# Issue order and timing of the row-max score matmuls on TensorE in the attention phase

A Trainium2 kernel in raw Bass, reviewed for correctness before it was run.

## The reference

~~~python
import numpy as np
import jax
import jax.numpy as jnp
def _softmax(x, axis=-1):
    return jax.nn.softmax(x, axis=axis)
def _gelu(x):
    return jax.nn.gelu(x, approximate=True)
def _silu(x):
    return jax.nn.silu(x)
def _sigmoid(x):
    return jax.nn.sigmoid(x)
def _layernorm(x, axis=-1, eps=1e-05):
    m = jnp.mean(x, axis=axis, keepdims=True)
    v = jnp.var(x, axis=axis, keepdims=True)
    return (x - m) / jnp.sqrt(v + eps)
def _scatter_add(tgt, idx, src, axis=0):
    return tgt.at[idx].add(src)
def _segment_sum(src, seg, n):
    return jax.ops.segment_sum(src, seg, n)
kernel_name = 'mk_recurrent_d1_jaxref_r8_89405d'
def setup_inputs(seed: int=0):
    np.random.seed(seed)
    _w = jnp.asarray
    def _L0_attn_setup():
        import jax, jax.numpy as jnp
        import numpy as np
        D = 128
        H = 16
        DH = D // H
        key = jax.random.key(seed)
        ks = jax.random.split(key, 7)
        s = 0.02
        return {'z': jax.random.normal(ks[0], (8, 128, D), dtype=jnp.float32), 'ln_w': jnp.ones((D,), dtype=jnp.float32), 'ln_b': jnp.zeros((D,), dtype=jnp.float32), 'W_qkv': jax.random.normal(ks[1], (D, 3 * D), dtype=jnp.float32) * s, 'b_qkv': jnp.zeros((3 * D,), dtype=jnp.float32), 'W_proj': jax.random.normal(ks[2], (D, D), dtype=jnp.float32) * s, 'b_proj': jnp.zeros((D,), dtype=jnp.float32)}
    _L0_attn_in = _L0_attn_setup()
    def _L0_ffn_setup():
        import jax, jax.numpy as jnp
        import numpy as np
        from jax import lax
        D = 128
        H = 512
        E = 8
        TOPK = 2
        key = jax.random.key(seed)
        ks = jax.random.split(key, 7)
        s = 0.02
        return {'x': jax.random.normal(ks[0], (2, 256, D), dtype=jnp.float32), 'W1': jax.random.normal(ks[1], (E, D, H), dtype=jnp.float32) * s, 'b1': jnp.zeros((E, H), dtype=jnp.float32), 'W2': jax.random.normal(ks[2], (E, H, D), dtype=jnp.float32) * s, 'b2': jnp.zeros((E, D), dtype=jnp.float32), 'Wr': jax.random.normal(ks[3], (D, E), dtype=jnp.float32) * s, 'br': jnp.zeros((E,), dtype=jnp.float32)}
    _L0_ffn_in = _L0_ffn_setup()
    _d = {'L0_attn_z': _L0_attn_in['z'], 'L0_attn_ln_w': _L0_attn_in['ln_w'], 'L0_attn_ln_b': _L0_attn_in['ln_b'], 'L0_attn_W_qkv': _L0_attn_in['W_qkv'], 'L0_attn_b_qkv': _L0_attn_in['b_qkv'], 'L0_attn_W_proj': _L0_attn_in['W_proj'], 'L0_attn_b_proj': _L0_attn_in['b_proj'], 'L0_ffn_W1': _L0_ffn_in['W1'], 'L0_ffn_b1': _L0_ffn_in['b1'], 'L0_ffn_W2': _L0_ffn_in['W2'], 'L0_ffn_b2': _L0_ffn_in['b2'], 'L0_ffn_Wr': _L0_ffn_in['Wr'], 'L0_ffn_br': _L0_ffn_in['br']}
    _x0 = _d['L0_attn_z']
    _d['L0_attn_z'] = jax.random.normal(jax.random.fold_in(jax.random.key(seed), 1), (4, 1024, 128), dtype=_x0.dtype)
    del _x0
    return _d
def reference(L0_attn_z, L0_attn_ln_w, L0_attn_ln_b, L0_attn_W_qkv, L0_attn_b_qkv, L0_attn_W_proj, L0_attn_b_proj, L0_ffn_W1, L0_ffn_b1, L0_ffn_W2, L0_ffn_b2, L0_ffn_Wr, L0_ffn_br):
    def _L0_attn_ref(z, ln_w, ln_b, W_qkv, b_qkv, W_proj, b_proj):
        import jax, jax.numpy as jnp
        import numpy as np
        D = 128
        H = 16
        DH = D // H
        b, n, d = z.shape
        mu = jnp.mean(z, axis=-1, keepdims=True)
        var = jnp.var(z, axis=-1, keepdims=True)
        zn = (z - mu) / jnp.sqrt(var + 1e-05) * ln_w + ln_b
        qkv = (zn @ W_qkv + b_qkv).reshape(b, n, 3, H, DH)
        q = qkv[:, :, 0].transpose(0, 2, 1, 3)
        k = qkv[:, :, 1].transpose(0, 2, 1, 3)
        v = qkv[:, :, 2].transpose(0, 2, 1, 3)
        scale = 1.0 / jnp.sqrt(jnp.asarray(DH, dtype=z.dtype))
        scores = jnp.einsum('bhqd,bhkd->bhqk', q, k) * scale
        attn = jax.nn.softmax(scores, axis=-1)
        msa = jnp.einsum('bhqk,bhkd->bhqd', attn, v)
        msa_cat = msa.transpose(0, 2, 1, 3).reshape(b, n, d)
        out = msa_cat @ W_proj + b_proj
        return z + out
    def _L0_ffn_ref(x, W1, b1, W2, b2, Wr, br):
        import jax, jax.numpy as jnp
        import numpy as np
        from jax import lax
        D = 128
        H = 512
        E = 8
        TOPK = 2
        B, S, _ = x.shape
        xf = x.reshape(-1, D)
        logits = xf @ Wr + br
        topv, _ = lax.top_k(logits, TOPK)
        thresh = topv[:, TOPK - 1:TOPK]
        masked = jnp.where(logits >= thresh, logits, -jnp.inf)
        weights = jax.nn.softmax(masked, axis=-1)
        h = jax.nn.gelu(jnp.einsum('td,edh->eth', xf, W1) + b1[:, None, :], approximate=False)
        expert_out = jnp.einsum('eth,ehd->etd', h, W2) + b2[:, None, :]
        out = jnp.einsum('etd,te->td', expert_out, weights)
        return out.reshape(B, S, D)
    x = L0_attn_z
    xn = _layernorm(x, axis=-1)
    s = _L0_attn_ref(xn, L0_attn_ln_w, L0_attn_ln_b, L0_attn_W_qkv, L0_attn_b_qkv, L0_attn_W_proj, L0_attn_b_proj)
    g = _silu(_L0_ffn_ref(xn, L0_ffn_W1, L0_ffn_b1, L0_ffn_W2, L0_ffn_b2, L0_ffn_Wr, L0_ffn_br))
    x = x + s * g
    return x
_drawn_inputs = setup_inputs
def setup_inputs(seed=0):
    import zlib
    import numpy as np
    out = dict(_drawn_inputs(seed))
    spreads = {'L0_attn_ln_w': (1.0, 0.6),
     'L0_attn_ln_b': (0.0, 0.8),
     'L0_attn_b_qkv': (0.0, 0.8),
     'L0_attn_b_proj': (0.0, 0.8),
     'L0_ffn_b1': (0.0, 0.8),
     'L0_ffn_b2': (0.0, 0.1),
     'L0_ffn_br': (0.0, 0.1)}
    factors = {'L0_attn_W_qkv': 8.0, 'L0_attn_W_proj': 8.0, 'L0_ffn_W1': 2.961, 'L0_ffn_W2': 2.671}
    for name, (base, spread) in spreads.items():
        noise = np.random.default_rng([zlib.crc32(name.encode()), seed]).standard_normal(out[name].shape)
        drawn = base * np.exp(spread * noise) if base else spread * noise
        out[name] = jnp.asarray(drawn.astype(out[name].dtype))
    for name, factor in factors.items():
        out[name] = (out[name] * factor).astype(out[name].dtype)
    return out
~~~

## The kernel before

This version passed the check below.

Parts that the change does not touch are left out, as marked.

~~~python
from contextlib import ExitStack
import concourse.bass as bass
from concourse import mybir
ALU = mybir.AluOpType
ACT = mybir.ActivationFunctionType
AX = mybir.AxisListType
F32 = mybir.dt.float32
F32R = mybir.dt.float32r
BF16 = mybir.dt.bfloat16
I32 = mybir.dt.int32
P = 128
TG = 512
TT = TG // P
PARTS = 3
SLOTS = 6
Q_PARTS = (0, 1, 2, 0, 1, 0)
K_PARTS = (0, 1, 0, 1, 0, 2)
HALF = 64
VC = 32
EPS = 1e-5
class Chain:
    def __init__(self, eng, sem):
# ... lines 23 to 37 left out
def attention_and_experts(nc, x, ln_w, ln_b, w_qkv, b_qkv, w_proj, b_proj, w1, b1, w2, b2, w_r, b_r, out):
    B, N, D = x.shape
    E, _, HID = w1.shape
    H = 16
    DH = D // H
    SCALE = float(DH) ** -0.5
    NG = B * N // TG
    HC = HID // P
    HT = E * HC
    KT = N // P
    NT = N // P
    RAW = 8
    RAW_V = 6
    LAG = 8
    PAIRS = B * H // 2
    PB = H // 2
    QROWS = DH * SLOTS
    SROWS = QROWS + PARTS
    VR = DH + 1
    PR = 4
    MXR = 3
    SC = HID // P - 1
    HS = E * SC
    HR = 4
    FR = 3
    WBR = 4
    assert D == P and N % TG == 0 and N // TG == 2 and HID % P == 0 and SROWS <= HALF
    x_g = x.rearrange("b (g t p) d -> (b g) p t d", p=P, t=TT)
    out_g = out.rearrange("b (g t p) d -> (b g) p t d", p=P, t=TT)
    q_dram = nc.dram_tensor("q_rows_dram", (B, D, SLOTS, N), BF16, kind="Internal").ap()
    k_dram = nc.dram_tensor("k_rows_dram", (B, D, SLOTS, N), BF16, kind="Internal").ap()
    w_dram = nc.dram_tensor("expert_w_dram", (NG, TT, E, P), F32, kind="Internal").ap()
    r_dram = nc.dram_tensor("rden_dram", (PAIRS, 2 * 2, TG), F32, kind="Internal").ap()
    m_dram = nc.dram_tensor("neg_max_dram", (PAIRS, 2, VC // NT, N), BF16, kind="Internal").ap()
    with ExitStack() as ctx:
        def sb(name, shape, dt=F32, c=ctx):
            return c.enter_context(nc.sbuf_tensor(name, shape, dt))
        def sem(name):
            return ctx.enter_context(nc.semaphore(name))
        xh = sb("xn_t_hi", [P, NG, TG], F32R)
        xl = sb("xn_t_lo", [P, NG, TG], F32R)
        ffn = sb("ffn_t", [P, NG, TG])
        v_sb = sb("v_sb", [P, B * KT, H, VR])
        q_s = sb("q_stack", [P, 2, N], BF16)
        k_s = sb("k_stack", [P, 2, N], BF16)
        q_m = sb("q_max_stack", [P, 2, N], BF16)
        k_m = sb("k_max_stack", [P, 2, 2, N], BF16)
        ident = sb("ident", [P, P])
        cols = sb("cols", [P, 64])
        mx = sb("neg_max_half", [P, MXR, 2, 2 * NT])
        nm = sb("neg_max_rest", [P, 2, 2, NT])
        nmp = sb("neg_max_parts", [P, 2, 2, VC // NT, NT], BF16)
        nmT = sb("neg_max_t", [P, 2, 2 * VC], BF16)
        ffn_ctx = ExitStack()
        fs = lambda name, shape, dt=F32: sb(name, shape, dt, ffn_ctx)
        w1h = fs("w1_hi", [P, E, HID], F32R)
        w1l = fs("w1_lo", [P, E, HID], F32R)
        w2h = fs("w2_hi", [P, E, SC * D], F32R)
        w2l = fs("w2_lo", [P, E, SC * D], F32R)
        w2f = fs("w2_full", [P, E, D])
        wbc = fs("expert_w_bc", [P, WBR, TG])
        hh = fs("h_hi", [P, HR, TG], F32R)
        hl = fs("h_lo", [P, HR, TG], F32R)
        h32 = fs("h_split", [P, FR, TG])
        hf = fs("h_full", [P, 2, TG])
        prod = fs("prod", [P, 2, TG])
        acc = fs("acc", [P, TG])
        xz = fs("xz", [P, TT, D])
        xnT = fs("xn_t", [P, TG])
        znT = fs("zn_t", [P, TG])
        qkf = fs("qk_full", [P, 2, TG])
        qkp = fs("qk_parts", [P, 2, PARTS, TG], BF16)
        wqkv_sb = fs("wqkv_sb", [P, 3 * D])
        wr_sb = fs("wr_sb", [P, E])
        bv_bc = fs("bv_bc", [P, D])
        br_bc = fs("br_bc", [P, E])
        st1 = fs("bn_parts", [P, TT, 6])
        mv = fs("mean_var", [P, TT, 2])
        nwt = fs("newton", [P, 7, TT])
        lg = fs("logits", [P, TT, E])
        top = fs("top8", [P, TT, 8])
        rt = fs("router", [P, 6, TT, E])
        rs = fs("router_sum", [P, 2, TT])
        wT = xnT[0:TT * E, 0:P]
        gt = qkf[:, 0, :]
        rows = acc[0:48, 0:P]
        ffn_ctx.close()
        w_raw = ffn
        v_raw = v_sb[:, KT:, :, :].rearrange("p t h r -> p (t h r)")
        att_ctx = ExitStack()
        ats = lambda name, shape, dt=F32: sb(name, shape, dt, att_ctx)
        p_sb = ats("p_ring", [P, PR, 2, 2, TG])
        wp_sb = ats("wp_sb", [P, D])
        o_sb = ats("o_sb", [P, 2, TG])
        heads = ats("heads_t", [P, NG, TG])
        rden_t = ats("rden_t", [P, 2, 2, TG])
        den = ats("den", [P, 2, 2 * 2 * TG // P])
        rden = ats("rden", [P, 2, 2 * 2 * TG // P])
        wp_last = ats("wp_last", [2 * DH, D])
        rden_last = ats("rden_last", [P, 2, 2, TT])
        msa = ats("msa", [P, 2, TT, 2 * DH])
        msaT = ats("msa_t", [2 * DH, 2, TG])
        y = ats("y", [P, NG, TG])
        x_out = ats("x_out", [P, NG, TT, D])
        att_ctx.close()
        psum = ctx.enter_context(nc.psum_tensor("psum", [P, 8 * TG], F32))
        bank = [psum[:, i * TG:(i + 1) * TG] for i in range(8)]
        b5, b6, b7 = bank[5], bank[4], bank[7]
        scores_bank = [psum[:, 2 * i * TG:(2 * i + 2) * TG] for i in range(2)]
        o_bank = bank[4]
        early_bank = [bank[6], bank[7]]
        MAXES = [(p, t, c) for p in range(PAIRS) for t in range(NT) for c in range(2)]
        EARLY_PAIRS = 9
        EARLY = EARLY_PAIRS * 4 * NT + 2 * NT
        BLOCKS = PAIRS * KT
        MAX_FROM = 2
        TRIO = 3
        ALL_SINGLES = [m + (hh,) for m in MAXES for hh in (1, 0)]
        SINGLES = ALL_SINGLES[EARLY:]
        def block_units(n):
            first = TRIO * (n - MAX_FROM)
            if first < 0:
                return (), ()
            at = [min(len(SINGLES), first + k) for k in (0, 2, 3)]
            return range(at[0], at[1]), range(at[1], at[2])
        def done_block(p):
            return MAX_FROM + (4 * NT * (p + 1) - EARLY - 1) // TRIO
        min_at = {done_block(p) + 1: p for p in range(EARLY_PAIRS, PAIRS)}
        turn_at = {done_block(p) + 3: p for p in range(EARLY_PAIRS, PAIRS)}
        def mx_at(u):
            p, t, c, hh = SINGLES[u]
            return ((p % MXR) * 2 + c) * 2 * NT + hh * NT + t
        def max_bank(u):
            if u % TRIO == TRIO - 1:
                return bank[7]
            beside = u + 1 if u % TRIO == 0 else u - 1
            return bank[6 if beside < len(SINGLES) and mx_at(u) > mx_at(beside) else 5]
        ENDS_FROM = BLOCKS - 2 * KT + 3
        EARLY_AT = [HT + 4 + (7 * m) // 10 for m in range(EARLY)]
        EARLY_DONE = [EARLY_AT[(p + 1) * 4 * NT - 1] for p in range(EARLY_PAIRS)]
        EARLY_MIN = [d + 2 for d in EARLY_DONE]
        EARLY_TURN = [d + 7 for d in EARLY_DONE]
        def maxes_of(p):
            return (p + 1) * 4 * NT
        C_B1, C_B2 = 0, HT
        C_LNW, C_LNB, C_BQ, C_BK, C_BP = (HT + E + i for i in range(5))
        NROW = HT + E + 5
        BESIDE = NG - NG // B
        def col(i):
            return cols[:, i:i + 1]
        sems = {}
        def S(name):
            if name not in sems:
                sems[name] = sem("s_" + name)
            return sems[name]
        s_wbc = [sem(f"s_wbc{e}") for e in range(E)]
        def wait(eng, name, it, per, k):
            if isinstance(it, int):
                if it * per + k > 0:
                    eng.wait_ge(S(name), it * per + k)
            else:
                eng.wait_ge(S(name), it * per + k)
        def raw_slot(n):
            return n if n < RAW + RAW_V else n - RAW - RAW_V
        def raw(n):
            k = raw_slot(n)
            return w_raw[:, k, :] if k < RAW else v_raw[:, (k - RAW) * TG:(k - RAW + 1) * TG]
        def weights_lo(eng, n):
            e = n // 2
            hi, lo = ((w1h, w1l), (w2h, w2l))[n % 2]
            eng.wait_ge(S("w_hi"), n + 1)
            w = HID if n % 2 == 0 else SC * D
            eng.tensor_tensor(lo[:, e, :], raw(n)[:, 0:w], hi[:, e, :].bitcast(F32), ALU.subtract)\
                .then_inc(S("w_lo"), 1)
        def G(t, g):
            return t[:, g, :] if isinstance(g, int) else t[:, bass.ds(g, 1), :].rearrange("p a t -> p (a t)")
        def project_bank(g):
            return bank[5 + 2 * (g % 2)]
        def y_bank(g):
            return bank[2 if g == NG - 1 else 6]
        def split(i):
            return i % HC < SC
        def nth(i):
            return (i // HC) * SC + min(i % HC, SC)
        def by_vector(i):
            return i % HC == 0
        def hl_done(eng, g, i):
            if i < 0:
                g, i = g - 1, i + HT
            if g < 0:
                return
            if by_vector(i):
                eng.wait_ge(S("hl_v"), g * E + i // HC + 1)
            else:
                eng.wait_ge(S("hl_p"), (g * E + i // HC) * (SC - 1) + i % HC)
        def gelu_done(eng, g, i):
            if i < 0:
                g, i = g - 1, i + HT
            if g < 0:
                return
            if split(i):
                eng.wait_ge(S("h32"), g * HS + nth(i) + 1)
            else:
                eng.wait_ge(S("hf"), g * E + i // HC + 1)
        def chunk(j):
            return (j // SC) * HC + j % SC
        block = ctx.enter_context(nc.Block())
        AHEAD = {13: 0, 14: 1, 17: 2, 22: 3}
        AHEAD_V = {15: 0, 16: 1, 20: 2, 22: 3}
        def prepare_first(pre, experts, extra=None, ahead=AHEAD):
            run_slots(range(HT), (pre(0), 0), (extra or {}, 0),
                      ({at: experts(0).get(k, []) for at, k in ahead.items()}, 0))
        def expert_phase(experts, pre, first=None, extra=None, foremost=None):
            full = range(HT)
            extra = extra or {}
            for g in range(NG):
                now = {k: steps for k, steps in experts(g).items() if g or k not in AHEAD.values()}
                plans = [(foremost or {}, g * HT)]
                plans.append((first or {}, 0) if g == 0 else (experts(g - 1), HT))
                plans.append((extra, g * HT))
                if g + 1 < NG:
                    plans.append((pre(g + 1), 0))
                plans.append((now, 0))
                run_slots(full, *plans)
            run_slots(range(LAG), (foremost or {}, NG * HT), (experts(NG - 1), HT), (extra, NG * HT))
        QP_ST = 6 * 16
        def sp_weight(sp, n):
# ... lines 265 to 355 left out
        def sp_score_rows(sp, p):
            if p > 1:
                sp.wait_ge(S("S"), 2 * KT * (p - 1))
            sp_rows(sp, p, q_s, k_s, "st")
        @block.sync
        def _(sp):
# ... lines 362 to 418 left out
            for n in range(BLOCKS):
                p, kt = divmod(n, KT)
                if kt == 1 and 1 <= p < PAIRS - 1:
                    sp_score_rows(sp, p + 1)
                if n in turn_at:
                    sp_store_max(sp, turn_at[n])
                if kt == 4 and 1 <= p < PAIRS - 1:
                    sp_load_max(sp, p + 1)
                for q in range(EARLY_PAIRS, PAIRS):
                    if n == done_block(q) and q + 2 < PAIRS:
                        sp_max_rows(sp, q + 2)
                if p > 0 and kt == 2:
                    sp_heads(sp, p - 1)
                if p > 0 and kt == (7 if p < PAIRS - 1 else 6):
                    sp_rden_out(sp, p - 1)
                if p > 1 and kt == 1:
                    sp_rden_in(sp, p - 2)
                if p == PAIRS - 1 and kt == 7:
                    sp_rden_in(sp, p - 1)
            for g in range(NG):
# ... lines 439 to 447 left out
        def _(pool):
# ... lines 449 to 505 left out
            def experts(g):
# ... lines 507 to 524 left out
                for i in range(HT):
                    if split(i) and not by_vector(i):
                        plan.setdefault(i, []).append(low_h(i))
                return plan
# ... lines 529 to 536 left out
            def normalise_heads(b):
# ... lines 538 to 542 left out
                for a in range(2):
                    g = 2 * b + a
                    pool.tensor_tensor(heads[rows, g, :], heads[rows, g, :], rden_t[rows, b % 2, a, :], ALU.mult)\
                        .then_inc(S("hn"), 1)
            beside = {EARLY_MIN[p] + 1: [lambda p=p: neg_parts(p)] for p in range(EARLY_PAIRS)}
            for n in range(6):
                beside[4 * n + 3] = [lambda n=n: max_padding(n)]
            beside[30] = [value_ones]
            prepare_first(pre, experts, {11: [padding]})
# ... lines 552 to 565 left out
        def _(act):
# ... lines 567 to 578 left out
            def pre(g):
# ... lines 580 to 592 left out
                def z_t():
                    if isinstance(g, int) and g == 0:
                        act.wait_ge(S("cols"), 1)
                    wait(act, "t2", g, 1, 1)
# ... lines 597 to 605 left out
                def qk(w):
                    def step():
                        wait(act, ("q", "k")[w], g, 1, 1)
                        wait(act, "qp", g, 2, w - 1)
                        if w == 0 and g > 1:
                            act.wait_ge(S("gated"), g - 1)
                        bk, bias = ((b5, C_BQ), (b6, C_BK))[w]
# ... lines 613 to 652 left out
            def hi(ns):
                return [lambda n=n: weights_hi(n) for n in ns]
            pieces = {}
            for n in range(6, 2 * E):
                at = 1 + 2 * (n - 6)
                pieces[at] = [lambda n=n: weights_hi(n, 0)]
                pieces[at + 1] = [lambda n=n: weights_hi(n, 1)]
            prepare_first(pre, experts, {9: hi(range(2)), 12: hi(range(2, 4)), 24: hi(range(4, 6))})
            expert_phase(experts, pre, first=pieces)
            def o_copy(p):
                act.wait_ge(S("PV"), KT * (p + 1))
                if p > 1:
                    act.wait_ge(S(f"o_st{p % 2}"), 64 * (p // 2))
                    act.wait_ge(S(f"den{p % 2}"), 16 * (p // 2))
                act.activation(o_sb[:, p % 2, :], o_bank[:, :], ACT.Copy).then_inc(S("oe"), 1)
            for n in range(BLOCKS):
                p, kt = divmod(n, KT)
                for a in range(2):
                    s = 2 * n + a
                    if a == 0 and n >= PR:
                        act.wait_ge(S("PV"), n - PR + 1)
                    act.wait_ge(S("S"), s + 1)
                    act.activation(p_sb[:, n % PR, a, :, :].rearrange("p h t -> p (h t)"), scores_bank[s % 2],
                                   ACT.Exp, scale=SCALE).then_inc(S("P"), 1)
                if kt == 1 and p > 0:
                    o_copy(p - 1)
            o_copy(PAIRS - 1)
# ... lines 680 to 683 left out
        def _(pe):
# ... lines 685 to 705 left out
                        m = pe.matmul(b5[:, t * E:(t + 1) * E], xnT[:, t * P:(t + 1) * P], wr_sb[:, :],
                                      start=True, stop=True)
                    m.then_inc(S("lg"), 1)
                def qk():
                    wait(pe, "znT", g, 1, 1)
                    wait(pe, "dlt", g, 1, 1)
                    if g == 0:
                        pe.wait_ge(S("wqkv"), 16)
                    pe.matmul(b5[:, :], wqkv_sb[:, 0:D], znT[:, :], start=True, stop=True).then_inc(S("q"), 1)
                    pe.matmul(b6[:, :], wqkv_sb[:, D:2 * D], znT[:, :], start=True, stop=True).then_inc(S("k"), 1)
                def w_t():
                    wait(pe, "w", g, 1, 1)
                    wait(pe, "qf", g, 1, 1)
                    pe.transpose(b5[0:TT * E, 0:P], rt[:, 5, :, :].rearrange("p t e -> p (t e)"), ident[:, :])\
                        .then_inc(S("wt"), 1)
                def v():
                    wait(pe, "kf", g, 1, 1)
                    for t in range(TT):
                        m = pe.matmul(b6[:, t * P:(t + 1) * P], znT[:, t * P:(t + 1) * P], wqkv_sb[:, 2 * D:3 * D],
                                      start=True, stop=True)
                    m.then_inc(S("v"), 1)
                return {9: [t1], 12: [logits], 15: [t2], 18: [qk], 21 if g else 26: [w_t], 25: [v]}
            def experts(g):
                def up(i):
                    def step():
                        if i == 0:
                            wait(pe, "xl", g, 1, 1)
                        if isinstance(g, int) and g == 0 and i % HC == 0:
                            n = 2 * (i // HC) + 2
                            pe.wait_ge(S("w_lo"), n)
                        gelu_done(pe, g, i - 2)
                        e, c = i // HC, i % HC
                        o = bank[i % 2][:, :]
                        ws = slice(c * P, (c + 1) * P)
                        pe.matmul(o, w1l[:, e, ws], G(xh, g), start=True, stop=False)
                        pe.matmul(o, w1h[:, e, ws], G(xh, g), start=False, stop=False)
                        pe.matmul(o, w1h[:, e, ws], G(xl, g), start=False, stop=True).then_inc(S("h"), 1)
                    return step
                def down(i):
                    def step():
                        e, c = i // HC, i % HC
                        if c == 0:
                            wait(pe, "stt", g, E, e - 1)
                        o = bank[2 + e % 2][:, :]
                        ws = slice(c * D, (c + 1) * D)
                        if not split(i):
                            wait(pe, "hf", g, E, e + 1)
                            if isinstance(g, int) and g == 0 and e == 0:
                                pe.wait_ge(S("w2f"), 16)
                            pe.matmul(o, w2f[:, e, :], hf[:, e % 2, :], start=False, stop=True).then_inc(S("m2"), 1)
                            return
                        j = nth(i)
                        at = (g * HS + j) % HR
                        wait(pe, "hh", g, HS, j + 1)
                        pe.matmul(o, w2l[:, e, ws], hh[:, at, :], start=(c == 0), stop=False)
                        pe.matmul(o, w2h[:, e, ws], hh[:, at, :], start=False, stop=False)
                        hl_done(pe, g, i)
                        pe.matmul(o, w2h[:, e, ws], hl[:, at, :], start=False, stop=False).then_inc(S("m2"), 1)
                    return step
                plan = {i: [up(i)] for i in range(HT)}
                for i in range(HT):
                    plan.setdefault(i + 3, []).append(down(i))
                return plan
            def early_scores(m):
                p, t, c, hh = ALL_SINGLES[m]
                if (t, c, hh) == (0, 0, 1):
                    pe.wait_ge(S(f"mst{p % 2}"), 64 * (p // 2 + 1))
                if m > 1:
                    pe.wait_ge(S("R"), m - 1)
                pe.matmul(early_bank[m % 2][:, :], q_m[:, p % 2, t * P:(t + 1) * P],
                          k_m[:, p % 2, hh, c * TG:(c + 1) * TG], start=True, stop=True).then_inc(S("M"), 1)
            def max_scores(u):
                p, t, c, hh = SINGLES[u]
                if (t, c, hh) == (0, 0, 1):
                    pe.wait_ge(S(f"mst{p % 2}"), 64 * (p // 2 + 1))
                if u == 0:
                    pe.wait_ge(S("R"), EARLY)
                    pe.wait_ge(S("vd"), NG)
                elif u >= TRIO and u % TRIO != 1:
                    pe.wait_ge(S("R"), EARLY + u - (1 if u % TRIO == 0 else 2))
                rows = slice(HALF * hh, HALF * hh + QROWS)
                pe.matmul(max_bank(u)[:, :], q_m[rows, p % 2, t * P:(t + 1) * P],
                          k_m[rows, p % 2, hh, c * TG:(c + 1) * TG], start=True, stop=True).then_inc(S("M"), 1)
            beside = {}
            for m in range(EARLY):
                beside.setdefault(EARLY_AT[m], []).append(lambda m=m: early_scores(m))
            prepare_first(pre, experts)
            expert_phase(experts, pre, extra=beside)
            def scores(s, singles):
                n, a = divmod(s, 2)
                p, kt = divmod(n, KT)
                slot = p % 2
                if s > 1:
                    pe.wait_ge(S("P"), s - 1)
                if (kt, a) == (0, 0):
                    pe.wait_ge(S(f"st{slot}"), 64 * (p // 2 + 1))
                    pe.wait_ge(S(f"m_ld{slot}"), 32 * (p // 2 + 1))
                for hh in range(2):
                    rows = slice(HALF * hh, HALF * hh + SROWS)
                    i = pe.matmul(scores_bank[s % 2][:, hh * TG:(hh + 1) * TG], k_s[rows, slot, kt * P:(kt + 1) * P],
                                  q_s[rows, slot, a * TG:(a + 1) * TG], start=True, stop=True)
                i.then_inc(S("S"), 1)
                for u in singles:
                    max_scores(u)
            def pv(n):
                p, kt = divmod(n, KT)
                b = p // PB
                pe.wait_ge(S("P"), 2 * n + 2)
                if n == 0:
                    pe.wait_ge(S("v_ones"), 1)
                if kt == 0:
                    if p > 0:
                        pe.wait_ge(S("oe"), p)
                    else:
                        pe.wait_ge(S("o_zero"), 1)
                for hh in range(2):
                    for a in range(2):
                        at = VC * (2 * hh + a)
                        i = pe.matmul(o_bank[at:at + VR, :], v_sb[:, b * KT + kt, 2 * (p % PB) + hh, :],
                                      p_sb[:, n % PR, a, hh, :], start=(kt == 0), stop=(kt == KT - 1),
                                      skip_group_check=True)
                i.then_inc(S("PV"), 1)
            def last_out():
                pe.wait_ge(S("oe"), PAIRS)
                for j in range(TT):
                    i = pe.transpose(o_bank[:, j * P:(j + 1) * P], o_sb[:, (PAIRS - 1) % 2, j * P:(j + 1) * P],
                                     ident[:, :])
                i.then_inc(S("ot"), 1)
            def last_turn(a):
                pe.wait_ge(S("od"), 1)
                pe.wait_ge(S("P"), 2 * BLOCKS)
                for j in range(TT):
                    m = pe.transpose(bank[a][0:2 * DH, j * P:(j + 1) * P], msa[:, a, j, :], ident[:, :])
                m.then_inc(S("tm"), 1)
            def project(g):
                if g == 0:
                    pe.wait_ge(S("wp"), 32)
                    pe.wait_ge(S("R"), EARLY + len(SINGLES))
                wait(pe, "hn", 0, 0, g + 1)
                wait(pe, "y", 0, 0, g - 1)
                rows = slice(0, D) if g < BESIDE else slice(0, D - 2 * DH)
                i = pe.matmul(project_bank(g)[:, :], wp_sb[rows, :], heads[rows, g, :], start=True, stop=g < BESIDE)
                if g < BESIDE:
                    i.then_inc(S("tp"), 1)
            def project_last(g):
                pe.wait_ge(S("tmc_a" if g == BESIDE else "tmc"), 1)
                pe.matmul(project_bank(g)[:, :], wp_last[:, :], msaT[:, g - BESIDE, :], start=False, stop=True)\
                    .then_inc(S("tp"), 1)
            def y_turn(g):
                wait(pe, "yg", 0, 0, g + 1)
                if g < NG - 1:
                    wait(pe, "ty", 0, 0, g)
                for t in range(TT):
                    m = pe.transpose(y_bank(g)[:, t * P:(t + 1) * P], y[:, g, t * P:(t + 1) * P], ident[:, :])
                m.then_inc(S("tt"), 1)
            ends = {}
            for g in range(BESIDE):
                ends.setdefault(4 * g, []).append(lambda g=g: project(g))
                ends.setdefault(4 * g + 2, []).append(lambda g=g: y_turn(g))
            pe.wait_ge(S("h32"), NG * HS)
            pe.wait_ge(S("hf"), NG * E)
            for n in range(BLOCKS):
                p, kt = divmod(n, KT)
                halves = block_units(n)
                at = 2 * (n - ENDS_FROM)
                scores(2 * n, halves[0])
                for step in ends.get(at, []):
                    step()
                if n == 0:
                    pe.wait_ge(S("stt"), NG * E)
                scores(2 * n + 1, halves[1])
                if n > 1:
                    pv(n - 2)
                for step in ends.get(at + 1, []):
                    step()
            pv(BLOCKS - 2)
            pv(BLOCKS - 1)
            for at in range(2 * (BLOCKS - ENDS_FROM), 4 * BESIDE + 1):
                for step in ends.get(at, []):
                    step()
            last_out()
            for g in range(BESIDE, NG):
                project(g)
            for a in range(2):
                last_turn(a)
            for step in (project_last, y_turn):
                for g in range(BESIDE, NG):
                    step(g)
        @block.vector
        def _(dve):
            ch = Chain(dve, S("dve_own"))
            def spread(t0, t1):
                def step():
                    for t in range(t0, t1):
                        i = dve.bn_stats(st1[:, t, :], xz[:, t, :])
                    ch.mark(i)
                return step
            def pre(g):
                def moments():
                    ch.sync()
                    wait(dve, "nwt", g, 2, 0)
                    for t in range(TT):
                        i = dve.bn_aggr(mv[:, t, :], st1[:, t, :])
                    i.then_inc(S("mom"), 1)
                def x_here():
                    wait(dve, "x", g, 16, 16)
                def low_x():
                    wait(dve, "xh", g, 1, 1)
                    dve.tensor_tensor(G(xl, g), xnT[:, :], G(xh, g).bitcast(F32), ALU.subtract)\
                        .then_inc(S("xl"), 1)
                def router_top():
                    wait(dve, "lg", g, 1, 1)
                    if g == 0:
                        dve.wait_ge(S("br"), 16)
                    ch.mark(dve.tensor_tensor(lg[:, :, :], b5[:, 0:TT * E].rearrange("p (t e) -> p t e", e=E),
                                              br_bc[:, :].unsqueeze(1).broadcast_to([P, TT, E]), ALU.add))
                    ch.sync()
                    for t in range(TT):
                        i = dve.max(top[:, t, :], lg[:, t, :])
                    ch.mark(i)
                    ch.sync()
                    dve.tensor_tensor(rt[:, 0, :, :], lg[:, :, :], top[:, :, 0:1].broadcast_to([P, TT, E]),
                                      ALU.subtract).then_inc(S("dlt"), 1)
                    ch.mark(dve.tensor_tensor(rt[:, 2, :, :], lg[:, :, :], top[:, :, 1:2].broadcast_to([P, TT, E]),
                                              ALU.is_ge))
                def router_weights():
                    wait(dve, "th", g, 1, 1)
                    ch.mark(dve.tensor_scalar(rt[:, 3, :, :], rt[:, 1, :, :], 1.0, None, ALU.add))
                    ch.mark(dve.tensor_scalar(rt[:, 4, :, :], rt[:, 1, :, :], -1.0, 1.0, ALU.mult, ALU.add))
                    ch.sync()
                    ch.mark(dve.reciprocal(rt[:, 4, :, :], rt[:, 4, :, :]))
                    ch.sync()
                    ch.mark(dve.tensor_tensor(rt[:, 3, :, :], rt[:, 3, :, :], rt[:, 4, :, :], ALU.mult))
                def router_sum():
                    ch.sync()
                    ch.mark(dve.tensor_tensor(rt[:, 3, :, :], rt[:, 3, :, :], rt[:, 2, :, :], ALU.mult))
                    ch.sync()
                    ch.mark(dve.tensor_reduce(rs[:, 0, :], rt[:, 3, :, :], AX.X, ALU.add))
                    ch.sync()
                    ch.mark(dve.reciprocal(rs[:, 1, :], rs[:, 0, :]))
                def router_done():
                    ch.end()
                    wait(dve, "wt", g, 1, 0)
                    dve.tensor_tensor(rt[:, 5, :, :], rt[:, 3, :, :],
                                      rs[:, 1, :].unsqueeze(2).broadcast_to([P, TT, E]), ALU.mult)\
                        .then_inc(S("w"), 1)
# ... lines 952 to 970 left out
            def experts(g):
# ... lines 972 to 1008 left out
                for i in range(HT):
                    if split(i) and by_vector(i):
                        plan.setdefault(i + 1, []).append(low_h(i))
                return plan
            def row_max(units):
                if not units:
                    return
                for u in units:
                    p, t, c, hh = SINGLES[u]
                    if (t, c, hh) == (0, 0, 1):
                        dve.wait_ge(S("mn"), p - MXR + 1)
                dve.wait_ge(S("M"), EARLY + units[-1] + 1)
                flat = mx[:, :, :, :].rearrange("p s c n -> p (s c n)")
                at = sorted(mx_at(u) for u in units)
                if len(at) == 2:
                    dve.tensor_reduce(flat[:, at[0]:at[1] + 1:at[1] - at[0]],
                                      psum[:, 5 * TG:7 * TG].rearrange("p (u t) -> p u t", u=2), AX.X, ALU.max,
                                      negate=True).then_inc(S("R"), 2)
                else:
                    dve.tensor_reduce(flat[:, at[0]:at[0] + 1], max_bank(units[0]), AX.X, ALU.max,
                                      negate=True).then_inc(S("R"), 1)
            def half_min(p):
                dve.wait_ge(S("R"), maxes_of(p))
                if p > 1:
                    dve.wait_ge(S("nmp"), p - 1)
                halves = [mx[:, p % MXR, c, :].rearrange("p (h t) -> p h t", h=2) for c in range(2)]
                dve.tensor_tensor(nm[:, p % 2, :, :], halves[0], halves[1], ALU.min).then_inc(S("mn"), 1)
            def max_turn(p):
                dve.wait_ge(S("nmp"), p + 1)
# ... lines 1038 to 1041 left out
            def early_max(m):
                def step():
                    p, t, c, hh = ALL_SINGLES[m]
                    if p >= MXR and (t, c, hh) == (0, 0, 1):
                        dve.wait_ge(S("mn"), p - MXR + 1)
                    dve.wait_ge(S("M"), m + 1)
# ... lines 1048 to 1050 left out
            def lo(ns):
                return [lambda n=n: weights_lo(dve, n) for n in ns]
            def o_zero():
                dve.wait_ge(S("vd"), NG)
                dve.memset(o_bank[:, :], 0.0).then_inc(S("o_zero"), 1)
            beside = {(NG - 1) * HT + 2: [o_zero]}
            passes = {}
            for m in range(EARLY):
                passes.setdefault(EARLY_AT[m], []).append(early_max(m))
            for p in range(EARLY_PAIRS):
                beside.setdefault(EARLY_MIN[p], []).append(lambda p=p: half_min(p))
                beside.setdefault(EARLY_TURN[p], []).append(lambda p=p: max_turn(p))
            prepare_first(pre, experts, {12: lo(range(2)), 14: lo([2]), 17: lo([3]), 27: lo([4]), 29: lo([5])}, AHEAD_V)
            expert_phase(experts, pre, first={2 * (n - 6) + 3: lo([n]) for n in range(6, 2 * E)}, extra=beside, foremost=passes)
# ... lines 1065 to 1103 left out
            for g in range(BESIDE):
                ends.setdefault(4 * g, []).append(lambda g=g: (sum_y(g), gate_y(g)))
                ends.setdefault(4 * g + 2, []).append(lambda g=g: finish(g))
            dve.wait_ge(S("vd"), NG)
            for n in range(BLOCKS):
                halves = block_units(n)
                p, kt = divmod(n, KT)
                at = 2 * (n - ENDS_FROM)
                if n in min_at:
                    half_min(min_at[n])
                row_max(halves[0])
                if n in turn_at:
                    max_turn(turn_at[n])
                if p > 0 and kt == (6 if p < PAIRS - 1 else 5):
                    head_rden(p - 1)
                for step in ends.get(at, []):
                    step()
                row_max(halves[1])
                for step in ends.get(at + 1, []):
                    step()
# ... lines 1124 to 1133 left out
_INS = ["L0_attn_z", "L0_attn_ln_w", "L0_attn_ln_b", "L0_attn_W_qkv", "L0_attn_b_qkv", "L0_attn_W_proj",
        "L0_attn_b_proj", "L0_ffn_W1", "L0_ffn_b1", "L0_ffn_W2", "L0_ffn_b2", "L0_ffn_Wr", "L0_ffn_br"]
def kernel(**inputs):
# ... lines 1137 to 1142 left out
    for name in _INS:
        a = _np.ascontiguousarray(inputs[name])
        arrays[f"in_{name}_dram"] = a
        args.append(nc.dram_tensor(f"in_{name}_dram", a.shape, _mybir.dt.from_np(a.dtype), kind="ExternalInput").ap())
    shape = inputs["L0_attn_z"].shape
    args.append(nc.dram_tensor("out_0_dram", shape, _mybir.dt.float32, kind="ExternalOutput").ap())
# ... lines 1149 to 1152 left out
~~~

## The change

The change reorders the spare row-max matmuls that run beside the attention scores. Within each two-unit group the upper-half matmul (`hh` = 1) goes first. In every block with `kt == KT_COPY` after the first pair, the third unit moves up beside the other two, ahead of the second score matmul. The bank waits follow whichever unit is issued first, through `leads`.

~~~diff
--- before.py
+++ after.py
@@ -150,8 +150,9 @@
         EARLY_PAIRS = 9
         EARLY = EARLY_PAIRS * 4 * NT + 2 * NT
         BLOCKS = PAIRS * KT
         MAX_FROM = 2
+        KT_COPY = 3
         TRIO = 3
         ALL_SINGLES = [m + (hh,) for m in MAXES for hh in (1, 0)]
         SINGLES = ALL_SINGLES[EARLY:]
         def block_units(n):
@@ -163,8 +164,10 @@
         def done_block(p):
             return MAX_FROM + (4 * NT * (p + 1) - EARLY - 1) // TRIO
         min_at = {done_block(p) + 1: p for p in range(EARLY_PAIRS, PAIRS)}
         turn_at = {done_block(p) + 3: p for p in range(EARLY_PAIRS, PAIRS)}
+        def issue_order(units):
+            return sorted(units, key=lambda u: (u % TRIO == TRIO - 1, -SINGLES[u][3]))
         def mx_at(u):
             p, t, c, hh = SINGLES[u]
             return ((p % MXR) * 2 + c) * 2 * NT + hh * NT + t
         def max_bank(u):
@@ -777,13 +780,14 @@
             def max_scores(u):
                 p, t, c, hh = SINGLES[u]
                 if (t, c, hh) == (0, 0, 1):
                     pe.wait_ge(S(f"mst{p % 2}"), 64 * (p // 2 + 1))
-                if u == 0:
+                leads = u % TRIO == TRIO - 1 or u == issue_order(range(u - u % TRIO, u - u % TRIO + 2))[0]
+                if u < TRIO and leads:
                     pe.wait_ge(S("R"), EARLY)
                     pe.wait_ge(S("vd"), NG)
-                elif u >= TRIO and u % TRIO != 1:
-                    pe.wait_ge(S("R"), EARLY + u - (1 if u % TRIO == 0 else 2))
+                elif u >= TRIO and leads:
+                    pe.wait_ge(S("R"), EARLY + u - u % TRIO - (0 if u % TRIO == TRIO - 1 else 1))
                 rows = slice(HALF * hh, HALF * hh + QROWS)
                 pe.matmul(max_bank(u)[:, :], q_m[rows, p % 2, t * P:(t + 1) * P],
                           k_m[rows, p % 2, hh, c * TG:(c + 1) * TG], start=True, stop=True).then_inc(S("M"), 1)
             beside = {}
@@ -804,9 +808,9 @@
                     rows = slice(HALF * hh, HALF * hh + SROWS)
                     i = pe.matmul(scores_bank[s % 2][:, hh * TG:(hh + 1) * TG], k_s[rows, slot, kt * P:(kt + 1) * P],
                                   q_s[rows, slot, a * TG:(a + 1) * TG], start=True, stop=True)
                 i.then_inc(S("S"), 1)
-                for u in singles:
+                for u in issue_order(singles):
                     max_scores(u)
             def pv(n):
                 p, kt = divmod(n, KT)
                 b = p // PB
@@ -867,14 +871,15 @@
             for n in range(BLOCKS):
                 p, kt = divmod(n, KT)
                 halves = block_units(n)
                 at = 2 * (n - ENDS_FROM)
-                scores(2 * n, halves[0])
+                ahead = n > KT and kt == KT_COPY
+                scores(2 * n, [*halves[0], *halves[1]] if ahead else halves[0])
                 for step in ends.get(at, []):
                     step()
                 if n == 0:
                     pe.wait_ge(S("stt"), NG * E)
-                scores(2 * n + 1, halves[1])
+                scores(2 * n + 1, () if ahead else halves[1])
                 if n > 1:
                     pv(n - 2)
                 for step in ends.get(at + 1, []):
                     step()
~~~

## The check

The check is the build for the chip, then a run in the instruction-level simulator with its race detector on. The run must end, and the outputs must be finite and agree with the reference within bounds. The ways it can end:

A. it passes
B. a data race: two accesses to the same memory (SBUF, PSUM or DRAM) that nothing orders, a PSUM bank conflict among them
C. a semaphore race: a wait that different increments can meet, or an increment or clear that is not ordered with a wait and can change what the wait sees
D. deadlock or hang: instructions wait on each other for ever, whether the build finds the cycle, the simulator stops, or the run times out
E. NaN or inf turns up in an output or on the way
F. wrong values: finite, but they differ from the reference by more than the check allows
G. a read of memory that was never written or still holds another tile's data, or an access out of bounds
H. the build refuses the kernel: no space, an operand or instruction that the hardware rules do not allow, or a check of the builder such as low-precision accumulation
I. the chip stops the program with an error

## The review, before the run

Sizes: NG = 8, KT = NT = 8, PAIRS = 32, and 32 row-max matmuls per pair. EARLY = 304, so SINGLES has 720 units and fills blocks 2 to 241. `hh` is 1 for even u and 0 for odd u. Groups with odd base therefore now issue u+1, u, u+2.

**PSUM banks 5, 6, 7.** Row-max reads add 2 to R for a pair and 1 for the third unit. For group k the leader waits for EARLY+3k-1, which is the previous pair read out. The third unit waits for EARLY+3k, which is the previous third read out. These equal the old thresholds, and `leads` puts the pair wait on the first unit issued. For k = 0, units 0 and 2 wait for R >= EARLY and `vd`. Safe. `max_bank` does not depend on issue order, so banks 5 and 6 still match the sorted `mx_at` columns.

**M against VectorE.** `row_max` waits for `EARLY + units[-1] + 1`. Both pair matmuls still precede the third, and the Trainium skill (TensorE page) says matmuls complete in program order. Counts 3k+2 and 3k+3 still mean what they did. Safe.

**Operands loaded before use.** The `mst` wait sits on (t, c, hh) = (0, 0, 1). That unit is still the first of its pair to issue at every position modulo 3. Safe.

**Deadlock.** At `kt` 3 the third unit now waits for block n-1's third read before `scores(2 * n + 1)`. VectorE's visible work in that block needs M from block n-1 and Pool's `nmp`, neither of which visibly depends on the later scores or on `pv(n - 2)`. At a pair boundary `mst` for pair p is waited on one matmul earlier. For p >= 11 its load is queued at `done_block(p - 2)`, about ten blocks before. At n = 243 and 251 the unit lists are empty. No cycle found.

**Operand slots reused.** This is the weak place. `q_m` and `k_m` have two slots, and pair q+2 overwrites pair q: `if n == done_block(q) and q + 2 < PAIRS: sp_max_rows(sp, q + 2)`. The body of `sp_max_rows` is not shown. Its sibling `sp_score_rows` waits on the matmul semaphore `S`, so the likely form is a wait on `M` for `maxes_of(q)`, which is 32(q+1).

That threshold relies on M counting units in pair order, and the new order crosses pair boundaries. Pair p starts at u = 32p-304, with u % 3 = (2p-1) % 3. For p % 3 == 1 the first unit of pair p is the middle of its group and the last unit of pair p-1 is the base.

Take p = 10: u = 16 and base 15, in block 7.
- The old order was 15 (pair 9, t=7, c=1, hh=0), then 16 (pair 10, hh=1).
- The new order is 16, then 15.
- Before the group M = 304+15 = 319. Unit 16 raises it to 320 = `maxes_of(9)`.
- Unit 15 has not finished and still reads `q_m[0:48, 1, ...]` and `k_m[0:48, 1, 0, ...]`.
- `done_block(9)` = 2 + 15//3 = 7, so the sync engine is then ready to load pair 11 into slot 1.

A wait for M >= 320 is met by unit 16, so nothing orders unit 15's read before the DMA write. DMA latency would probably keep the values right, but a race detector should report it. The same happens at p = 13, 16, 19, 22, 25 and 28. The old order made 320 mean that pair 9 was finished.

If the hidden wait is on R, the paired reduce jumps from 319 to 321 after both matmuls, and the reuse is safe. The decision rests on that line.

**Numerics and shapes.** The same matmuls, rows and banks are used, with `start=True, stop=True` on each. No value changes.

Least trust: the meaning of M at a pair boundary, against the reload of `q_m` and `k_m`.

Chances: A 27%, B 63%, C 2%, D 4%, E 0.5%, F 2%, G 0.5%, H 0.5%, I 0.5%.
Forecast: B.

## The result

The version failed with a data race.

~~~text
RaceCondition: Single-core race (core 0)
WRITE(q_max_stack) without proper synchronization with prior op READ(q_max_stack) which is PE instruction #1932, but this WRITE is only synchronized with PE instructions through #1931. The current op is SDMA packets on HWDGE queue of SP (qSPDynamicHW) engines 0,1,2,3,4,5,6,7,8,9,10,11,12,13,14,15 (#239 on engine 0).
Prior Instruction I-8332 :  PE Matmult out=[dt.float32@psum_set+2560:[[4096, 128], [1, 512]]] in=[dt.bfloat16@k_max_stack_set+2560:[[4096, 48], [1, 512]], dt.bfloat16@q_max_stack_set+1920:[[2048, 48], [1, 128]]] start_tensor_calc=True stop_tensor_calc=True tile_size=(64, 128) tile_position=(0, 0)  update:S[s_M]++1
Current Instruction I-418 :  SP DMACopy wait:S[s_M]>=320 out=[dt.bfloat16@q_max_stack_set+1024:[[2048, 48], [1, 1024]]] in=[dt.bfloat16@q_rows_dram_set+1081344:[[1024, 48], [1, 1024]]] queue=qSPDynamicHW mode=Copy oob_is_err=True cce_op=AluOpType.bypass single_packet=False ant_dge_precooked=True  update:S[s_mst1]+=16
~~~

## The repair

A later version passed the same check. Against the failing version:

~~~diff
--- before.py
+++ after.py
@@ -348,19 +348,19 @@
             if b > 1:
                 sp.wait_ge(S("hn"), 2 * (b - 1))
             for hh in range(2):
                 h = 2 * (p % PB) + hh
                 sp.dma_start(rden_t[DH * h:DH * (h + 1), b % 2, :, :].rearrange("r a t -> r (a t)"),
                              r_dram[p, 2 * hh:2 * hh + 2, :].rearrange("a t -> (a t)").partition_broadcast(DH))\
                     .then_inc(S(f"r_ld{b}"), 16)
         def sp_max_rows(sp, p):
             if p > 1:
-                sp.wait_ge(S("M"), maxes_of(p - 2))
+                sp.wait_ge(S("M"), maxes_of(p - 2) + (1 if p - 2 >= EARLY_PAIRS else 0))
             sp_rows(sp, p, q_m, k_m, "mst")
         def sp_score_rows(sp, p):
             if p > 1:
                 sp.wait_ge(S("S"), 2 * KT * (p - 1))
             sp_rows(sp, p, q_s, k_s, "st")
         @block.sync
         def _(sp):
             sp_load_x(sp, 0)
             for r0, r1, src in ((0, HT, b1.rearrange("e (c p) -> (e c) p", p=P)), (HT, HT + E, b2),
~~~

## Why

The fault is a semaphore threshold whose meaning the new issue order changed. The row-max matmuls each add 1 to `M`. The repair's diff shows how the sync engine of the failing version reuses an operand slot: `sp.wait_ge(S("M"), maxes_of(p - 2))`, followed by `sp_rows(sp, p, q_m, k_m, "mst")`. That wait frees pair p-2's slot only if the first 32(p-1) increments come from matmuls of pairs 0 to p-2.

The old loop `for u in singles:` issued units in pair order, so it held. `for u in issue_order(singles):` puts the unit with `hh` = 1 first inside each two-unit group, even when the two units belong to different pairs.

The counts for the reported case:
- EARLY is 304, so unit u is row-max matmul 304+u, and odd u has `hh` = 0.
- Pair 9 ends with unit 15 (t=7, c=1, hh=0). Unit 16 is the first of pair 10 (hh=1).
- Block 7 starts at `TRIO * (n - MAX_FROM)` = 15 and gives units 15 and 16 to `scores(14, ...)`. They issue as 16, 15.
- Units 0 to 14 bring `M` to 319. Unit 16 makes it 320, which is `maxes_of(9)`. Unit 15 makes it 321.

The DMA that loads pair 11 into slot 1 is therefore released by unit 16, while unit 15 may still read slot 1.

The tool's addresses agree:
- The write goes to `q_max_stack_set+1024`, which is slot 1. Its source offset 1081344 is 786432 + 48 * 6144: batch 1, row 48, head 6, so pair 11, lower half. It has `wait:S[s_M]>=320`.
- The read at `q_max_stack_set+1920` is 1024 + 7 * 128: slot 1, t=7.
- `k_max_stack_set+2560` is 2048 + 512: slot 1, hh=0, c=1.
- The PSUM offset 2560 is bank 5, which `max_bank(15)` yields.

So the prior read is unit 15, PE instruction #1932. The write is ordered only through #1931, which fits unit 16 issued just before.

The whole repair is the one wait. It adds 1 when `p - 2 >= EARLY_PAIRS`, so pair 11 now waits for 321, by which time both unit 16 and unit 15 have finished. At most one later matmul can overtake a pair's last, because only two units are ever swapped, so 1 is enough.

This is a cure, because the DMA is now truly ordered behind the read. The reordering itself stays.

The last unit of pair q sits at position (32q - 273) % 3 of its group. Among pairs 9 to 29, whose slots are loaded again, that is 0 for q = 9, 12, 15, 18, 21, 24 and 27, and there the addition is needed. For the other pairs it only waits one matmul longer, and that matmul reads the other slot. Pairs below 9 finish in `early_scores`, whose order is unchanged, and they get no addition.

The other parts of the change do not cause this. `ahead` needs `n > KT`, so it is false in block 7. The `leads` waits guard banks 5, 6 and 7, and the repair leaves them unchanged.

Not settled: the six later boundaries follow by arithmetic, since the tool reported only the first. The same wait also frees `k_m`, but no report on `k_m` is shown. Whether any value would have come out wrong is not shown either.

## On a chip

The hazard is real on a chip, since the tool found the DMA ordered behind PE only through #1931 and unit 15 need not have finished, but wrong values are unlikely: unit 15 has no wait of its own behind unit 16, and the Trainium skill (page "DMA: Bandwidth & Descriptors") puts the first byte of a sync-queue DMA at about 0.6 µs. The Trainium skill (page "TensorE: Matmul & The Clock Gate") gives an isolated 512-column matmul a gap of about 216 ns warm and 427 ns cold. That is a margin in time and not an ordering, and no chip run is shown.

## The review in hindsight

The review was right, in letter and in cause. The deciding step was to ask what each value of `M` stands for after the reorder: "That threshold relies on M counting units in pair order" is the substance of its slot paragraph, which then worked pair 10 through to 319, 320 and the late unit 15. The tool named the same slot, the same threshold of 320 and the same matmul.

The body of `sp_max_rows` was not printed. The review inferred a wait on `M` from the sibling `sp_score_rows` and said what would follow if the wait were on `R` instead. The line that the repair removes, and the wait in the tool's message, confirm the inference.

No real flaw was found in the counts: the bank thresholds, the block number and the list of seven boundaries agree with the code.

## What to carry to other kernels

When a change reorders instructions that increment one counting semaphore, list every wait on that semaphore, on all engines, and ask which instructions must have finished at each threshold. A count that is still reached may be reached by a different instruction. Give special care to groups that straddle a boundary, such as the last unit of one pair beside the first of the next, because a swap there lets the newer work stand in for the older. Here the bank waits were recomputed for the new order, but the wait that frees the operand slot lay in another engine's code and kept its old number.
